# A change to a kernel

A Trainium2 kernel in Tile for eight cores. Each change is traced through the code before it is run; then its result is given, and at the end why.

## The inputs

From the reference program:

~~~python
kernel_name = 'mk_cond_seq_d1_seqx_r2_dfc1d5'
~~~

The reference program's inputs, by name, type and shape, before any split over the cores:

~~~text
x: bfloat16 [64, 128, 1024]
cond_2048: bfloat16 [64, 1024]
L0_cond_W_ada: bfloat16 [2048, 1024]
L0_cond_b_ada: bfloat16 [2048]
L0_cond_Wq: bfloat16 [1024, 1024]
L0_cond_Wkd: bfloat16 [256, 1024]
L0_cond_Wku: bfloat16 [256, 256]
L0_cond_Wvu: bfloat16 [256, 256]
L0_cond_Wo: bfloat16 [1024, 1024]
~~~

## The kernel

This version passes the check below.

~~~python
import numpy as np
import ml_dtypes
import concourse.bass as bass
from concourse import mybir
from concourse.libnrt import PhysicalAddress, get_dma_mask_from_physical, logical_to_physical_core_id
BF = mybir.dt.bfloat16
F32 = mybir.dt.float32
ACT = mybir.ActivationFunctionType
ALU = mybir.AluOpType
AX = mybir.AxisListType.X
GROUPS = [list(range(8))]
NB = 8
U = 2
EPS = 1e-05
def input_shard_spec():
    c8 = ("core_a", "core_b", "hbm")
    return {
        "x": (c8, None, None),
        "L0_cond_W_ada": (c8, None),
        "L0_cond_b_ada": (c8,),
        "L0_cond_Wq": (None, c8),
        "L0_cond_Wkd": (None, c8),
        "L0_cond_Wo": (c8, None),
    }
def _tables():
    bf = ml_dtypes.bfloat16
    freqs = 1.0 / np.float32(10000.0) ** (np.arange(0, 64, 2, dtype=np.float32) / np.float32(64))
    ang = np.arange(128, dtype=np.float32)[None, :] * freqs[:, None]
    cos = np.tile(np.cos(ang), (4, 1)).astype(bf)
    sin = np.tile(np.sin(ang), (4, 1)).astype(bf)
    neg = np.zeros((128, 4, 128), np.float32)
    for p in range(128):
        if p % 32 < 4:
            neg[p, p % 32, :] = -1.0
    return np.concatenate(
        [np.eye(128, dtype=np.float32).astype(bf), cos, sin, neg.reshape(128, 512).astype(bf)], axis=1
    )
def route(lg, node4):
    me = logical_to_physical_core_id(lg, node4, trn_type="TRN2")
    to = logical_to_physical_core_id(lg - lg % 8, node4, trn_type="TRN2")
    pa = PhysicalAddress.from_phys(to)
    return get_dma_mask_from_physical(me, to), pa.pnc, pa.rid
def kernel(tc, ins, outs):
    nc = tc.nc
    x, cond = ins["x"], ins["cond_2048"]
    w_ada, b_ada = ins["L0_cond_W_ada"], ins["L0_cond_b_ada"]
    wq, wkd = ins["L0_cond_Wq"], ins["L0_cond_Wkd"]
    wku, wvu, wo = ins["L0_cond_Wku"], ins["L0_cond_Wvu"], ins["L0_cond_Wo"]
    out = outs[0]
    tab_d = nc.inline_tensor(_tables())
    with (
        tc.sbuf_pool(name="const", bufs=1) as cp,
        tc.sbuf_pool(name="work", bufs=2) as wp,
        tc.tile_pool(name="psQ", bufs=1, space=bass.MemoryType.PSUM) as psQ,
        tc.tile_pool(name="psO", bufs=1, space=bass.MemoryType.PSUM) as psO,
        tc.tile_pool(name="dram", bufs=1, space=bass.MemoryType.DRAM) as dp,
    ):
        sp_cm = tc.sbuf_pool(name="stage", bufs=1)
        sp = sp_cm.__enter__()
        rank0 = nc.sync.partition_id() == 0
        def bank(pool, tag):
            return lambda shape, dt=F32: pool.tile(shape, dt, name=tag, tag=tag)
        q0, q1, o0, o1 = bank(psQ, "q0"), bank(psQ, "q1"), bank(psO, "o0"), bank(psO, "o1")
        flip = dict(q=0, o=0)
        def qmm(shape, dt=F32):
            flip["q"] ^= 1
            return (q1, q0)[flip["q"]](shape, dt)
        def omm(shape, dt=F32):
            flip["o"] ^= 1
            return (o1, o0)[flip["o"]](shape, dt)
        psP_cm = tc.tile_pool(name="psP", bufs=4, space=bass.MemoryType.PSUM)
        psP = psP_cm.__enter__()
        def pmm(shape, dt=F32):
            return psP.tile(shape, dt, name="pp", tag="pp")
        def smm(shape, dt=F32):
            return psS.tile(shape, dt, name="S", tag="S")
        tab = cp.tile([128, 896], BF, name="tab")
        ident_t = cp.tile([128, 128], BF, name="ident")
        ident = ident_t[:]
        negsel = tab[:, 256:768].rearrange("p (j s) -> p j s", j=4)
        ones = cp.tile([128, 64], BF, name="ones")
        epst = cp.tile([128, 1], F32, name="epst")
        cond_s = sp.tile([128, 512], BF, name="cond_s")
        ada_s = sp.tile([128, 2, 1024], BF, name="ada_s")
        b_s = sp.tile([1, 256], BF, name="b_s")
        wq_s = sp.tile([128, 8, 128], BF, name="wq_s")
        wq_mine = [sp.tile([128, n], BF, name=f"wq_mine{i}") for i, n in enumerate((256, 256, 512))]
        wkd_s = sp.tile([128, 2, 128], BF, name="wkd_s")
        wkd_mine = sp.tile([128, 256], BF, name="wkd_mine")
        wku_s = sp.tile([128, 2, 256], BF, name="wku_s")
        wvu_s = sp.tile([128, 2, 256], BF, name="wvu_s")
        wo_s = sp.tile([128, 1024], BF, name="wo_s")
        xs = [cp.tile([128, 1024], BF, name=f"x{b}") for b in range(NB)]
        zw = cp.tile([128, 128], BF, name="zw")
        nc.vector.memset(zw[:], 0.0)
        nc.scalar.dma_start(out=ident, in_=tab_d[:, 0:128])
        nc.sync.dma_start(out=cond_s[:], in_=cond[:, :].rearrange("b (h k) -> (b h) k", h=2))
        nc.sync.dma_start(out=ada_s[:, 0], in_=w_ada[0:128, :])
        nc.scalar.dma_start(out=ada_s[:, 1], in_=w_ada[128:256, :])
        nc.scalar.preload_act_table_set("natural_log_exp_and_others")
        nc.sync.dma_start(out=b_s[:], in_=b_ada[:].rearrange("(o k) -> o k", o=1))
        nc.sync.dma_start(out=xs[0][:], in_=x[0, :, :])
        nc.sync.dma_start(out=wq_s[:], in_=wq[:, :].rearrange("(p r) k -> p r k", r=8))
        nc.sync.dma_start(out=wkd_s[:], in_=wkd[:, :].rearrange("(p r) k -> p r k", r=2))
        nc.sync.dma_start(out=xs[1][:], in_=x[1, :, :])
        nc.sync.dma_start(out=wku_s[:], in_=wku[:, :].rearrange("(r p) k -> p r k", p=128))
        nc.sync.dma_start(out=wvu_s[:], in_=wvu[:, :].rearrange("(r p) k -> p r k", p=128))
        nc.gpsimd.memset(ones[:], 1.0)
        nc.gpsimd.memset(epst[:], EPS)
        mtz = []
        for i in range(2):
            z = cp.tile([128, 128], BF, name=f"mtz{i}")
            nc.gpsimd.memset(z[:], 0.0)
            mtz.append(z)
        man = tc.manual_schedule(engines={mybir.EngineType.PE, mybir.EngineType.DVE, mybir.EngineType.Activation})
        man.__enter__()
        def tp8(dst, src):
            for kc in range(8):
                nc.tensor.transpose(dst[:, kc * 128 : kc * 128 + 128], src[:, kc * 128 : kc * 128 + 128], ident)
        condT = sp.tile([128, 8, 64], BF, name="condT")
        adaT = [sp.tile([128, 8, 128], BF, name=f"adaT{r}") for r in range(2)]
        warm_ps = pmm([128, 512])
        def warm(n):
            for i in range(n):
                nc.tensor.matmul(warm_ps[:, 0:128], lhsT=zw[:], rhs=zw[:], start=True, stop=True)
        warm(24)
        t = pmm([128, 1024], BF)
        for kk in range(4):
            nc.tensor.transpose(t[:, kk * 128 : kk * 128 + 128], cond_s[:, kk * 128 : kk * 128 + 128], ident)
        nc.vector.tensor_copy(
            condT[:].rearrange("p (h k) b -> p k b h", h=2), t[:, 0:512].rearrange("p (k b h) -> p k b h", k=4, h=2)
        )
        pr = pmm([128, 512])
        for r in range(2):
            for hh in range(2):
                t = (pmm if r == 0 else omm)([128, 1024], BF)
                for kk in range(4):
                    kc = hh * 4 + kk
                    nc.tensor.transpose(t[:, kk * 128 : kk * 128 + 128], ada_s[:, r, kc * 128 : kc * 128 + 128], ident)
                dst = adaT[r][:, hh * 4 : hh * 4 + 4, :]
                tv = t[:, 0:512].rearrange("p (k o) -> p k o", k=4)
                if hh == 0:
                    nc.scalar.copy(dst, tv)
                elif r == 0:
                    nc.vector.tensor_copy(dst, tv)
                else:
                    for i in (0, 2):
                        nc.vector.tensor_copy(dst[:, i : i + 2], tv[:, i : i + 2])
        for r in range(2):
            o = pr[:, r * 64 : r * 64 + 64]
            nc.tensor.matmul(o, lhsT=b_s[:, r * 128 : r * 128 + 128], rhs=ones[0:1, 0:64], start=True, stop=False)
            for kc in range(8):
                nc.tensor.matmul(o, lhsT=adaT[r][:, kc, :], rhs=condT[:, kc, :], start=False, stop=(kc == 7))
        proj = cp.tile([128, 8, 2, 8], F32, name="proj")
        mod = cp.tile([128, 8, 2, 8], F32, name="mod")
        nc.scalar.copy(proj[:].rearrange("p s r b -> p r s b"), pr[:, 0:128].rearrange("p (r s b) -> p r s b", r=2, s=8))
        wkt = pmm([128, 512])
        for r in range(2):
            nc.tensor.matmul(
                wkt[:, 0:256].rearrange("p (o r) -> p o r", r=2)[:, :, r], lhsT=wkd_s[:, r, :], rhs=ident, start=True, stop=True
            )
        wqt = [pmm([128, 512]), qmm([128, 512])]
        idv = ident.rearrange("p (g jf a) -> p g jf a", g=4, jf=8)
        for r in range(8):
            for h in range(2):
                ov = wqt[h][:].rearrange("p (jf g a r) -> p g jf a r", jf=4, g=4, a=4)
                nc.tensor.matmul(ov[:, :, :, :, r], lhsT=wq_s[:, r, :], rhs=idv[:, :, 4 * h : 4 * h + 4, :], start=True, stop=True)
        xhs, hTs, Q, B, lnt = {}, {}, {}, {}, {}
        def bn_half(b, s, end=True):
            if s == 0:
                st = wp.tile([128, 2, 6], F32, name="st", bufs=3)
                mv = wp.tile([128, 2], F32, name="mv", bufs=3)
                rs = wp.tile([128, 1], F32, name="rs", bufs=3)
                lnt[b] = mv, rs, st
            mv, rs, st = lnt[b]
            nc.vector.bn_stats(st[:, s, :], xs[b][:, s * 512 : s * 512 + 512])
            return bn_end(b) if s == 1 and end else None
        def bn_end(b):
            mv, rs, st = lnt[b]
            return nc.vector.bn_aggr(mv[:], st[:])
        def bn(b):
            bn_half(b, 0)
            return bn_half(b, 1)
        def rstd(b):
            mv, rs, _ = lnt[b]
            nc.scalar.activation(rs[:], mv[:, 1:2], ACT.Ln, bias=epst[:])
            nc.scalar.activation(rs[:], rs[:], ACT.Exp, scale=-0.5)
        def xhat(b):
            mv, rs, _ = lnt.pop(b)
            xh = xhs[b] = wp.tile([128, 1024], BF, name="xh", bufs=3)
            nc.vector.tensor_scalar(xh[:], xs[b][:], mv[:, 0:1], rs[:], op0=ALU.subtract, op1=ALU.mult)
        nc.scalar.copy(wkd_mine[:], wkt[:, 0:256])
        bn(0)
        nc.scalar.copy(wq_mine[0][:], wqt[0][:, 0:256])
        rstd(0)
        nc.scalar.copy(wq_mine[1][:], wqt[0][:, 256:512])
        gate = nc.scalar.copy(wq_mine[2][:], wqt[1][:])
        modw = mod[:].rearrange("p s r b -> p s (r b)")
        wqT = [cp.tile([128, 8, n, 128], BF, name=f"wqT{i}") for i, n in enumerate((2, 2, 4))]
        wkdT = cp.tile([128, 8, 256], BF, name="wkdT")
        gat = [(wkdT[:], wkd_mine)] + [(w[:].rearrange("p r c m -> p r (c m)"), m) for w, m in zip(wqT, wq_mine)]
        with tc.collective(replica_groups=GROUPS, shared_outs=[modw] + [d for d, _ in gat], sems=5) as cc:
            inc = cc.remote_dma_broadcast_einops(
                modw, proj[:].rearrange("p s r b -> p s (r b)"), remote_sem=cc.sems[0], rearrange="R P S F -> S P R F"
            )
            incs = [
                cc.remote_dma_broadcast_einops(d, m[:], remote_sem=cc.sems[1 + h], repeat="R p f -> S p R f")
                for h, (d, m) in enumerate(gat)
            ]
            cc.wait_inc(cc.sems[0], inc, acquire=[modw])
            for h, (d, _) in enumerate(gat):
                cc.wait_inc(cc.sems[1 + h], incs[h], acquire=[d])
        def late_load(out, in_, after):
            ld = nc.sync.dma_start(out=out, in_=in_)
            tc.add_manual_dep(
                ld.ins, after.ins.name,
                mybir.DependencyInfo(mybir.DependencyClass.Sync, mybir.DependencyReason.DATA), reason="exchange first",
            )
        warm(8)
        late_load(tab[:, 0:256], tab_d[:, 128:384], gate)
        late_load(xs[2][:], x[2, :, :], gate)
        late_load(wo_s[:], wo[:, :], gate)
        late_load(tab[:, 256:768], tab_d[:, 384:896], gate)
        for b in range(3, NB):
            late_load(xs[b][:], x[b, :, :], gate)
        wkuT = cp.tile([128, 2, 2, 4, 32], BF, name="wkuT")
        wvuT = cp.tile([128, 2, 256], BF, name="wvuT")
        woT = cp.tile([128, 8, 8, 128], BF, name="woT")
        modf = mod[:].rearrange("p R r b -> p (R r) b")
        modA = cp.tile([128, 8, 8], F32, name="modA")
        modB = modf[:, 8:16, :]
        def wkv_prep():
            t = pmm([128, 1024], BF)[:]
            for r in range(2):
                for c in range(2):
                    lo = (c * 2 + r) * 128
                    nc.tensor.transpose(t[:, lo : lo + 128], wku_s[:, r, c * 128 : c * 128 + 128], ident)
                    nc.tensor.transpose(t[:, 512 + lo : 640 + lo], wvu_s[:, r, c * 128 : c * 128 + 128], ident)
            def evac():
                for c in range(2):
                    nc.scalar.copy(
                        wkuT[:, c].rearrange("p f g i -> p g f i"),
                        t[:, c * 256 : c * 256 + 256].rearrange("p (g f i) -> p g f i", g=4, f=2),
                    )
                nc.scalar.copy(wvuT[:], t[:, 512:1024].rearrange("p (c o) -> p c o", c=2))
            return evac
        wo_mine = sp.tile([128, 8, 128], BF, name="wo_mine")
        wop = sp.tile([128, 8, 4, 32], BF, name="wop")
        def wo_perm():
            wv = wo_s[:].rearrange("p (g j f i) -> p f j g i", g=4, j=4, f=2)
            for f in range(2):
                nc.gpsimd.tensor_copy(wop[:, f * 4 : f * 4 + 4], wv[:, f])
        def wo_gather():
            t = omm([128, 1024], BF)
            tp8(t, wop[:].rearrange("p c g i -> p (c g i)"))
            nc.scalar.copy(wo_mine[:], t[:].rearrange("p (c n) -> p c n", c=8))
            dst = woT[:].rearrange("p r c n -> p r (c n)")
            with tc.collective(replica_groups=GROUPS, shared_outs=[dst], sems=1) as cc:
                inc = cc.remote_dma_broadcast_einops(
                    dst, wo_mine[:].rearrange("p c n -> p (c n)"), remote_sem=cc.sems[0], repeat="R p f -> S p R f"
                )
                cc.wait_inc(cc.sems[0], inc, acquire=[dst])
        def tr_pe1(b, mk):
            hTs[b] = wp.tile([128, 8, 128], BF, name="hT")
            t = mk([128, 1024], BF)
            tp8(t, xhs[b][:])
            return t
        def tr_mod1(b, t):
            for kc in range(8):
                nc.scalar.activation(
                    hTs[b][:, kc, :], t[:, kc * 128 : kc * 128 + 128], ACT.Identity,
                    scale=modA[:, kc, b : b + 1], bias=modB[:, kc, b : b + 1],
                )
        def tr(b, mk=qmm):
            tr_mod1(b, tr_pe1(b, mk))
        def tr_pe(b, mk, cut=4):
            hTs[b] = wp.tile([128, 8, 128], BF, name="hT")
            ts = [mk([128, 1024], BF), mk([128, 1024], BF)]
            for kc in range(8):
                i, k = (0, kc) if kc < cut else (1, kc - cut)
                nc.tensor.transpose(ts[i][:, k * 128 : k * 128 + 128], xhs[b][:, kc * 128 : kc * 128 + 128], ident)
            return ts
        def tr_mod(b, ts, cut=4):
            for kc in range(8):
                i, k = (0, kc) if kc < cut else (1, kc - cut)
                src, dst = ts[i][:, k * 128 : k * 128 + 128], hTs[b][:, kc, :]
                if i == 0:
                    nc.vector.tensor_scalar(dst, src, modA[:, kc, b : b + 1], modB[:, kc, b : b + 1], op0=ALU.mult, op1=ALU.add)
                else:
                    nc.scalar.activation(dst, src, ACT.Identity, scale=modA[:, kc, b : b + 1], bias=modB[:, kc, b : b + 1])
        def q_mm(b, h, jj, mk=qmm):
            alloc(b)
            if jj == 0:
                qps[b, h] = mk([128, 512])
            w = wqT[jj] if h == 0 else wqT[2][:, :, 2 * jj : 2 * jj + 2]
            for f in range(2):
                c0 = (f * 2 + jj) * 128
                for kc in range(8):
                    nc.tensor.matmul(
                        qps[b, h][:, c0 : c0 + 128], lhsT=w[:, kc, f, :], rhs=hTs[b][:, kc, :], start=(kc == 0), stop=(kc == 7)
                    )
            if jj == 1:
                nc.scalar.copy(Q[b]["q"][:, :, 2 * h : 2 * h + 2, :], qps.pop((b, h))[:].rearrange("p (f j t) -> p f j t", f=2, j=2))
        qps = {}
        def q_j(b, h, mk=qmm):
            q_mm(b, h, 0, mk), q_mm(b, h, 1)
        def kd(b, mk):
            alloc(b)
            ps = mk([128, 512])
            for r in range(2):
                for kc in range(8):
                    nc.tensor.matmul(
                        ps[:, r * 128 : r * 128 + 128], lhsT=wkdT[:, kc, r * 128 : r * 128 + 128],
                        rhs=hTs[b][:, kc, :], start=(kc == 0), stop=(kc == 7),
                    )
            nc.scalar.copy(Q[b]["ckv"][:], ps[:, 0:256].rearrange("p (r t) -> p r t", r=2))
        def alloc(b):
            if b in Q:
                return
            Q[b] = dict(
                q=wp.tile([128, 2, 5, 128], BF, name="q_s", bufs=3),
                ckv=wp.tile([128, 2, 128], BF, name="ckv"),
                v=wp.tile([128, 256], BF, name="v_s", bufs=3),
                c=wp.tile([128, 2, 5, 128], BF, name="cq", bufs=3),
                s=wp.tile([128, 2, 5, 128], BF, name="sq", bufs=3),
                r=wp.tile([128, 2, 5, 128], BF, name="qr", bufs=3),
            )
        def kv(b, mk=qmm):
            ckv = Q[b]["ckv"]
            ps = mk([128, 512])
            for f in range(2):
                for c in range(2):
                    nc.tensor.matmul(
                        ps[:, f * 128 : f * 128 + 128], lhsT=wkuT[:, c, f].rearrange("p g i -> p (g i)"),
                        rhs=ckv[:, c, :], start=(c == 0), stop=(c == 1),
                    )
            for c in range(2):
                nc.tensor.matmul(ps[:, 256:512], lhsT=ckv[:, c, :], rhs=wvuT[:, c, :], start=(c == 0), stop=(c == 1))
            nc.scalar.copy(Q[b]["q"][:, :, 4, :], ps[:, 0:256].rearrange("p (f t) -> p f t", f=2))
            nc.scalar.copy(Q[b]["v"][:], ps[:, 256:512])
        def rope(b, lo, hi):
            q, c, s_, r = (Q[b][k][:, :, lo:hi] for k in "qcsr")
            cosb = tab[:, 0:128].unsqueeze(1).unsqueeze(1).to_broadcast([128, 2, hi - lo, 128])
            sinb = tab[:, 128:256].unsqueeze(1).unsqueeze(1).to_broadcast([128, 2, hi - lo, 128])
            nc.vector.tensor_tensor(c, q, cosb, op=ALU.mult)
            nc.vector.tensor_tensor(s_, q, sinb, op=ALU.mult)
            nc.vector.tensor_tensor(r[:, 0], c[:, 0], s_[:, 1], op=ALU.subtract)
            nc.vector.tensor_tensor(r[:, 1], c[:, 1], s_[:, 0], op=ALU.add)
        def sc(b):
            qr = Q[b]["r"]
            S = smm([128, 4, 4, 128])
            for j in range(4):
                for f in range(2):
                    for g in range(4):
                        p = slice(32 * g, 32 * g + 32)
                        nc.tensor.matmul(
                            S[:, g, j, :], lhsT=qr[p, f, j, :], rhs=qr[p, f, 4, :],
                            start=(f == 0), stop=(f == 1), tile_position=(32 * g, 0),
                        )
            mz = mtz[b % 2]
            nc.vector.reduce_max(mz[:].rearrange("p (g j) -> p g j", g=4)[:, :, 0:4], S[:], axis=AX)
        def mtr(b, mk):
            t = mk([128, 1024], BF)
            nc.tensor.transpose(t[:, 0:128], mtz[b % 2][:], ident)
            mT = B[b, "m"] = wp.tile([128, 128], BF, name="mT")
            nc.vector.tensor_copy(mT[:], t[:, 0:128])
        def stx(b):
            qr, mT = Q[b]["r"], B[b, "m"]
            ST = smm([128, 4, 4, 128])
            for f in range(2):
                for g in range(4):
                    p = slice(32 * g, 32 * g + 32)
                    nc.tensor.matmul(
                        ST[:, g].rearrange("p j t -> p (j t)"), lhsT=qr[p, f, 4, :],
                        rhs=qr[p, f, 0:4, :].rearrange("p j t -> p (j t)"),
                        start=(f == 0), stop=(f == 1), tile_position=(32 * g, 0),
                    )
            for j in range(4):
                for g in range(4):
                    p = slice(32 * g, 32 * g + 32)
                    nc.tensor.matmul(
                        ST[:, g, j, :], lhsT=negsel[p, j, :], rhs=mT[p, :],
                        start=False, stop=(j == 3), tile_position=(32 * g, 0), skip_group_check=True,
                    )
            P = B[b, "P"] = wp.tile([128, 4, 512], BF, name="P")
            STf = ST[:].rearrange("p g j t -> p g (j t)")
            for cs in (slice(0, 256), slice(256, 512)) if b == NB - 1 else (slice(0, 512),):
                nc.scalar.activation(P[:, :, cs], STf[:, :, cs], ACT.Exp, scale=0.125)
        def pv(b):
            v_s, P = Q[b]["v"], B[b, "P"]
            sums = smm([128, 4, 512])[:, 0] if b == NB - 2 else o0([128, 512])[:]
            for g in range(4):
                nc.tensor.matmul(
                    sums[32 * g : 32 * g + 32], lhsT=ones[:, 0:32], rhs=P[:, g, :],
                    start=True, stop=True, tile_position=(0, 32 * g),
                )
            Ys = [mk([128, 512])[:] for mk in (q0, q1)]
            for dh in range(2):
                for g in range(4):
                    nc.tensor.matmul(
                        Ys[dh][32 * g : 32 * g + 32, :], lhsT=v_s[:, g * 64 + dh * 32 : g * 64 + dh * 32 + 32],
                        rhs=P[:, g, :], start=True, stop=True, tile_position=(0, 32 * g),
                    )
            lns = wp.tile([128, 512], F32, name="lns")
            nc.scalar.activation(lns[:], sums, ACT.Ln)
            nc.scalar.activation(lns[:], lns[:], ACT.Exp, scale=-1.0)
            yT = B[b, "y"] = wp.tile([128, 2, 4, 128], BF, name="yT", bufs=3)
            for dh in range(2):
                nc.vector.tensor_tensor(yT[:, dh].rearrange("p j t -> p (j t)"), Ys[dh], lns[:], op=ALU.mult)
        def pv_half(b, h):
            v_s, P = Q[b]["v"], B[b, "P"]
            if h == 0:
                B[b, "y"] = wp.tile([128, 2, 4, 128], BF, name="yT", bufs=3)
                B[b, "l"] = wp.tile([128, 512], F32, name="lns")
                sm, Y = q0([128, 512])[:, 0:256], q1([128, 512])
                y0, y1 = Y[:, 0:256], Y[:, 256:512]
            else:
                sm, Y = o1([128, 512])[:, 0:256], smm([128, 4, 512])
                y0, y1 = Y[:, 0, 0:256], Y[:, 1, 0:256]
            cs = slice(256 * h, 256 * h + 256)
            for dst, lh in ((sm, lambda g: ones[:, 0:32]), (y0, lambda g: v_s[:, g * 64 : g * 64 + 32]), (y1, lambda g: v_s[:, g * 64 + 32 : g * 64 + 64])):
                for g in range(4):
                    nc.tensor.matmul(
                        dst[32 * g : 32 * g + 32, :], lhsT=lh(g), rhs=P[:, g, cs], start=True, stop=True, tile_position=(0, 32 * g)
                    )
            B[b, "h", h] = sm, y0, y1
        def norm_half(b, h):
            sm, y0, y1 = B[b, "h", h]
            cs = slice(256 * h, 256 * h + 256)
            lns = B[b, "l"][:, cs]
            nc.scalar.activation(lns, sm, ACT.Ln)
            nc.scalar.activation(lns, lns, ACT.Exp, scale=-1.0)
            for dh, y in enumerate((y0, y1)):
                nc.vector.tensor_tensor(B[b, "y"][:, dh, 2 * h : 2 * h + 2].rearrange("p j t -> p (j t)"), y, lns, op=ALU.mult)
        ots = {}
        ops = {}
        def o_mm(b, n, mk):
            yT = B[b, "y"]
            ops[b, n] = mk([128, 512])
            for k in range(8):
                dh, j = k % 2, k // 2
                nc.tensor.matmul(
                    ops[b, n][:], lhsT=yT[:, dh, j, :], rhs=woT[:, 4 * n : 4 * n + 4, dh * 4 + j, :],
                    start=(k == 0), stop=(k == 7),
                )
        def o_fin(b, n):
            if n == 0:
                ots[b] = wp.tile([128, 1024], BF, name="ot", bufs=NB)
            cs = slice(n * 512, n * 512 + 512)
            nc.vector.tensor_tensor(ots[b][:, cs], ops.pop((b, n))[:], xs[b][:, cs], op=ALU.add)
            if b in SPLIT:
                send(b, n * 512, n * 512 + 512)
            elif n == 1:
                send(b, 0, 1024)
        def o(b, n, mk):
            o_mm(b, n, mk)
            o_fin(b, n)
        def o_quarter(b, q, mk, act=False):
            if b not in ots:
                ots[b] = wp.tile([128, 1024], BF, name="ot", bufs=NB)
            yT, ps = B[b, "y"], mk([128, 512])[:, 0:256]
            def mm(lo, hi):
                for k in range(lo, hi):
                    dh, j = k // 2 % 2, k // 4 * 2 + k % 2
                    nc.tensor.matmul(
                        ps, lhsT=yT[:, dh, j, :], rhs=woT[:, 2 * q : 2 * q + 2, dh * 4 + j, :],
                        start=(k == 0), stop=(k == 7 and not act),
                    )
                if act and hi == 8:
                    nc.tensor.matmul(ps, lhsT=ident, rhs=xs[b][:, q * 256 : q * 256 + 256], start=False, stop=True)
            def fin():
                cs = slice(q * 256, q * 256 + 256)
                if act:
                    nc.scalar.copy(ots[b][:, cs], ps)
                else:
                    nc.vector.tensor_tensor(ots[b][:, cs], ps, xs[b][:, cs], op=ALU.add)
                send_own(b, cs.start, cs.stop)
                send_rest(b, cs.start)
            return mm, fin
        SPLIT = (NB - 4, NB - 3, NB - 2, NB - 1)
        HBM = 4
        recvs = {}
        def recv_make(rp):
            for b in range(NB):
                t = (
                    dp.tile([7, 128, 1024], BF, name=f"recv{b}")[:] if b < HBM
                    else rp.tile([128, 7, 1024], BF, name=f"recv{b}")[:].rearrange("p r d -> r p d")
                )
                quarters = (0, 256, 512, 768, 1024)
                cuts = {NB - 1: quarters, NB - 2: quarters, NB - 3: (0, 512, 768, 1024)}.get(b, (0, 512, 1024) if b in SPLIT else (0, 1024))
                for lo, hi in zip(cuts, cuts[1:]):
                    recvs[b, lo] = (len(recvs), t[:, :, lo:hi])
        outv = out[:, :, :].rearrange("(r b) t d -> b r t d", b=NB)
        def send_own(b, lo, hi):
            nc.sync.dma_start(out=out[b, :, lo:hi], in_=ots[b][:, lo:hi], cond=rank0, cond_hint=True)
        def send_rest(b, lo):
            k, recv = recvs[b, lo]
            src = ots[b][:, lo : lo + recv.shape[2]]
            full = recv if b < HBM else recv.rearrange("r p d -> p r d")
            for arm in tc.SwitchCoreId([mybir.EngineType.Pool], n=256):
                rank = arm.logical % 8
                if rank == 0:
                    gc.wait_entry_barrier(synchronizes=[full])
                    tot = sum(bin(route(arm.logical + r, arm.node_id_4)[0]).count("1") for r in range(1, 8))
                    gc.wait_inc(gc.sems[k], tot, acquire=[full])
                else:
                    mask, pid, rid = route(arm.logical, arm.node_id_4)
                    done = gc.sems[len(recvs) + (bin(mask).count("1") == 16)] if b in SPLIT else None
                    gc.remote_dma(
                        recv[rank - 1], src, remote_sem=gc.sems[k], local_sem=done, pid=pid, routing_id=rid, dma_engine_mask=mask
                    )
                    if done is not None:
                        last = k == len(recvs) - 1
                        gc.wait_inc(done, bin(mask).count("1"), acquire_for_writing=[src], block_collective=last)
        def send_out(b, lo, hi):
            _, recv = recvs[b, lo]
            if b < HBM:
                nc.sync.dma_start(out=outv[b, 1:8, :, lo:hi], in_=recv, cond=rank0, cond_hint=True)
            else:
                nc.sync.dma_start(
                    out=outv[b, 1:8, :, lo:hi].rearrange("r t d -> t r d"), in_=recv.rearrange("r p d -> p r d"), cond=rank0, cond_hint=True
                )
        def send(b, lo, hi):
            send_own(b, lo, hi), send_rest(b, lo), send_out(b, lo, hi)
        def mods(b, ts, cut):
            for kc in (0, 4, 1, 5, 2, 6, 3, 7):
                i, k = (0, kc) if kc < 4 else (1, kc - 4)
                src, dst = ts[i][:, k * 128 : k * 128 + 128], hTs[b][:, kc, :]
                if i == 0:
                    nc.vector.tensor_scalar(dst, src, modA[:, kc, b : b + 1], modB[:, kc, b : b + 1], op0=ALU.mult, op1=ALU.add)
                else:
                    nc.scalar.activation(dst, src, ACT.Identity, scale=modA[:, kc, b : b + 1], bias=modB[:, kc, b : b + 1])
        def kd_mm(b, mk):
            alloc(b)
            ps = [mk([128, 512]) for _ in range(2)]
            for n, kc in enumerate((0, 4, 1, 5, 2, 6, 3, 7)):
                for r in range(2):
                    nc.tensor.matmul(
                        ps[r][:, 0:128], lhsT=wkdT[:, kc, r * 128 : r * 128 + 128], rhs=hTs[b][:, kc, :], start=(n == 0), stop=(n == 7)
                    )
            return ps
        turn = [1, 0]
        def kd_copy(b, ps):
            for r in range(2):
                nc.scalar.copy(Q[b]["ckv"][:, r, :], ps[r][:, 0:128])
        bn(1)
        xhat(0)
        wkv_evac = wkv_prep()
        t0 = tr_pe(0, omm)
        rstd(1)
        nc.vector.tensor_scalar_add(modA[:], modf[:, 0:8, :], 1.0)
        xhat(1)
        t1 = tr_pe(1, pmm)
        warm(4)
        mods(0, t0, 4)
        k0 = kd_mm(0, lambda sh: (pmm, qmm)[turn.pop()](sh))
        mods(1, t1, 4)
        kd_copy(0, k0)
        k1 = kd_mm(1, omm)
        q_mm(0, 0, 0)
        kd_copy(1, k1)
        wkv_evac()
        q_mm(0, 0, 1)
        psP_cm.__exit__(None, None, None)
        psS_cm = tc.tile_pool(name="psS", bufs=1, space=bass.MemoryType.PSUM)
        psS = psS_cm.__enter__()
        wo_perm()
        rope(0, 0, 2)
        kv(0, omm)
        rope(0, 4, 5)
        q_mm(1, 0, 0)
        bn(2)
        q_j(0, 1)
        rope(0, 2, 4)
        rstd(2), xhat(2)
        q_mm(1, 0, 1)
        kv(1)
        wo_gather()
        sp_cm.__exit__(None, None, None)
        rp_cm = tc.sbuf_pool(name="recv", bufs=1)
        recv_make(rp_cm.__enter__())
        gcm = tc.collective(
            replica_groups=GROUPS,
            shared_outs=[r if r.space == bass.MemoryType.DRAM else r.rearrange("r p d -> p r d") for _, r in recvs.values()],
            sems=len(recvs) + 2, alternate_barrier_sems=True,
        )
        gc = gcm.__enter__()
        for b in range(NB):
            last = b == NB - 1
            sc(b)
            if b == 0:
                tr(2, omm)
                q_j(1, 1)
                bn_half(3, 0)
                mtr(b, q1)
                bn_half(3, 1)
                stx(b)
                rope(1, 0, 5)
                rstd(3), xhat(3)
                q_j(2, 0, q1)
                pv(b)
                continue
            if b < NB - 2:
                tr(b + 2, o1)
            if not last:
                kd(b + 1, o0)
                if b > 1:
                    q_j(b + 1, 0, q0)
                rope(b + 1, 0, 2)
            if b < NB - 2:
                if b > 1:
                    q_j(b + 1, 1, q1), kv(b + 1, o1)
                else:
                    q_j(b + 1, 1, q0), kv(b + 1, o1)
                mtr(b, o0)
                stx(b)
                rope(b + 1, 2, 5)
                if b + 3 < NB:
                    bn(b + 3)
                    rstd(b + 3)
                o(b - 1, 0, o0)
                if b + 3 < NB:
                    xhat(b + 3)
                o(b - 1, 1, o1)
                pv(b)
            elif not last:
                o_mm(b - 1, 0, o1)
                mtr(b, o0)
                o_fin(b - 1, 0)
                stx(b)
                q_j(b + 1, 1, q1), kv(b + 1, o0)
                rope(b + 1, 2, 5)
                pv(b)
                for q in (2, 3):
                    a = o_quarter(b - 1, q, (o1, o0)[q - 2], act=(q == 2))
                    a[0](0, 8), a[1]()
                send_out(b - 1, 512, 768)
            else:
                for q in range(2):
                    a = o_quarter(b - 1, q, (o1, o0)[q], act=True)
                    a[0](0, 8), a[1]()
                    send_out(*((b - 2, 768, 1024) if q == 0 else (b - 1, 0, 256)))
                a, c = o_quarter(b - 1, 2, o1), o_quarter(b - 1, 3, o0, act=True)
                a[0](0, 1)
                mtr(b, q1)
                stx(b)
                a[0](1, 8), c[0](0, 2)
                pv_half(b, 0)
                a[1]()
                send_out(b - 1, 256, 512)
                norm_half(b, 0)
                c[0](2, 4)
                pv_half(b, 1)
                c[0](4, 8)
                norm_half(b, 1)
                send_out(b - 1, 512, 768)
                c[1]()
        qs = [o_quarter(NB - 1, q, mk) for q, mk in enumerate((o1, q0, q1, o0))]
        qs[0][0](0, 4), qs[1][0](0, 3)
        qs[0][0](4, 8), qs[0][1]()
        send_out(NB - 2, 768, 1024)
        qs[1][0](3, 8), qs[1][1]()
        qs[2][0](0, 8), qs[2][1]()
        send_out(NB - 1, 0, 256)
        qs[3][0](0, 8), qs[3][1]()
        for q in range(1, 4):
            send_out(NB - 1, q * 256, q * 256 + 256)
        gcm.__exit__(None, None, None)
        rp_cm.__exit__(None, None, None)
        psS_cm.__exit__(None, None, None)
        man.__exit__(None, None, None)
~~~

## The check

Each version is built for the chip and then run in the instruction-level simulator with its race detector on. The run must end, and the outputs must be finite and agree with the reference within bounds. A version can fail by a data race, a semaphore race, a deadlock, NaN or inf, wrong values, a read of memory that it has not written, or a refusal by the build. The simulator fills memory that was never written with NaN and refuses most reads of bytes that still belong to an earlier tile. Tile gives a tile its slot at its first write; tiles of one tag take their slots in the order in which the code first writes them, while other ready work may be reordered; a deadlock over slots is found when the kernel is built.

## Change 1, to the kernel above

~~~diff
--- before.py
+++ after.py
@@ -574,7 +574,7 @@
         rope(0, 2, 4)
         rstd(2), xhat(2)
         q_mm(1, 0, 1)
-        kv(1)
+        kv(1, omm)
         wo_gather()
         sp_cm.__exit__(None, None, None)
         rp_cm = tc.sbuf_pool(name="recv", bufs=1)
@@ -596,14 +596,16 @@
                 bn_half(3, 1)
                 stx(b)
                 rope(1, 0, 5)
+                q_j(2, 0, o1)
                 rstd(3), xhat(3)
-                q_j(2, 0, q1)
                 pv(b)
                 continue
-            if b < NB - 2:
+            if 1 < b < NB - 2:
                 tr(b + 2, o1)
             if not last:
                 kd(b + 1, o0)
+            if b == 1:
+                tr(3, o1)
                 if b > 1:
                     q_j(b + 1, 0, q0)
                 rope(b + 1, 0, 2)
@@ -611,7 +613,7 @@
                 if b > 1:
                     q_j(b + 1, 1, q1), kv(b + 1, o1)
                 else:
-                    q_j(b + 1, 1, q0), kv(b + 1, o1)
+                    q_j(b + 1, 1, q0), kv(b + 1, q1)
                 mtr(b, o0)
                 stx(b)
                 rope(b + 1, 2, 5)
~~~

### Trace

1. The diff in order.
   - Hunk 1: `kv(1)` becomes `kv(1, omm)`. The PSUM tag moves from the q pair to the o pair, and the o flip shifts for later `omm` calls.
   - Hunk 2a: in trip 0, `q_j(2, 0, ...)` moves before `rstd(3), xhat(3)` and from tag q1 to o1.
   - Hunk 2b: `tr(b + 2, o1)` is limited to `1 < b < NB - 2`. A new `if b == 1:` with `tr(3, o1)` is placed after `kd(b + 1, o0)`, and the unchanged lines below it keep their 16-space indent.
   - Hunk 3: for b = 1, `kv(b + 1, o1)` becomes `kv(b + 1, q1)`.

2. Hunk 1, flips. The `omm` calls run: adaT r=1 takes o0, o1; `tr_pe(0, omm)` o0, o1; `kd_mm(1, omm)` o0, o1; `kv(0, omm)` o0. So `kv(1, omm)` takes o1, `wo_gather` takes o0 and `tr(2, omm)` takes o1. Does any of these wait on a tile whose last reader is issued later? The readers of `kv(1)` are two `nc.scalar.copy` inside the function, those of `wo_gather` one copy, those of `tr(2)` eight activations; all stand before the next tile of the tag. It closes. On the q side, the default `q_j(1, 1)` now takes q1 instead of q0. The q1 tile before it, from `q_mm(1, 0, 0)`, is copied in `q_mm(1, 0, 1)`, which stands earlier.

3. Hunk 2a. `q_j(2, 0, o1)` follows `tr(2, omm)` on o1. `tr_mod1` has read that tile and written `hTs[2]` by then, so operands exist. Its copy fills `Q[2]["q"][:, :, 0:2, :]`. `pv(0)` uses o0, q0 and q1; q1 was last held by `mtr(b, q1)`, read by its `tensor_copy`. Nothing cycles.

4. Trip b = 1. Order: `sc(1)`, `kd(2, o0)`, `tr(3, o1)`, `rope(2, 0, 2)`, `q_j(2, 1, q0)`, `kv(2, q1)`, `mtr(1, o0)`. The nested `if b > 1` is false, which is right, since `q_j(2, 0, o1)` ran in trip 0. `hTs[3]` takes the slot of `hTs[1]`, last read by `q_j(1, 1)` in trip 0. `kd(2)` reads `hTs[2]`, still live in the other slot. The q0 and q1 tiles from `pv(0)` are read by its vector multiplies. Trip 1 closes.

5. Trip b = 2, by the new block structure. `tr(4, o1)` and `kd(3, o0)` run. Do `q_j(b + 1, 0, q0)` and `rope(b + 1, 0, 2)` still run? Both lines are indented under `if b == 1:`, which is now their enclosing block. With b = 2 the block is skipped, and inside it `b > 1` can never be true. So `q_j(3, 0, q0)` and `rope(3, 0, 2)` are never issued; no other line calls them for b = 3.

6. What trip 2 does write for batch 3. `q_j(3, 1, q1)` copies into heads 2:4 of `Q[3]["q"]`, `kv(3, o1)` into head 4, and `rope(3, 2, 5)` writes `Q[3]["r"][:, :, 2:5]`. Heads 0 and 1 of both `q` and `r` receive no write. The PSUM tags still drain: q1 is copied and o1 is copied, so the missing calls remove work without leaving a waiter.

7. Trip b = 3: `sc(3)` runs `lhsT=qr[p, f, j, :]` for j from 0 with `qr = Q[3]["r"]`. Who holds bytes of heads 0 and 1? Tag `qr` has `bufs=3`. `Q[0]["r"]`, `Q[1]["r"]` and `Q[2]["r"]` take the three slots, so the tile of batch 3 takes the slot of batch 0, after `stx(0)` released it. Heads 2:5 are newly written; heads 0:2 hold batch 0's rotated queries, bytes that still belong to an earlier tile. The simulator refuses that read.

8. Remaining places. Trips 4 to 6 repeat the omission for batches 5 to 7, and batch 4 loses it in trip 3. `o_quarter`, the sends and the semaphores are untouched. No new operand changes engine or dtype; o1 and q1 tiles are one bank each, as the Trainium skill's PSUM page bounds a matmul output.

9. Weighing. The tag moves drain in program order, so no slot cycle appears at build. The certain fault is the missing write of heads 0 and 1 for batch 3, met at the first matmuls of `sc(3)` on every schedule. Finite stale numbers would give wrong values only if the read were allowed, and it is refused first. Forecast: a read of another tile's data.

Verdict before the run: it reads memory that it has not written, or goes out of bounds (chance of passing: 2 in 100).

### Result

The version read memory that it had not written, or went out of bounds.

~~~text
concourse.bass_interp.WorkerFailure: Worker process crashed during simulation: 1 (exit code 1), 2 (exit code 1), 3 (exit code 1), 4 (exit code 1), 5 (exit code 1), 6 (exit code 1), 7 (exit code 1), 8 (exit code 1)
Worker 1 raised RuntimeError: Attempt to read data for sbuf tensor qr_1358 (id: 109) accessed memory that's potentially conflicting with
- qr_378 (line 326, id: 63)
(The other workers' errors are in this exception's `raised`, and on stderr.)
~~~

## Trying a fix

Steps 5 and 7 found this fault: in Worker 1's message `qr_1358` is the tile being read, likely batch 3's in `sc(3)`, and `qr_378` the conflicting one, likely batch 0's. Nesting `if b == 1:` under `if not last:` restores the query calls for batches 3 to 7.

~~~diff
--- before.py
+++ after.py
@@ -605,6 +605,6 @@
             if not last:
                 kd(b + 1, o0)
-            if b == 1:
-                tr(3, o1)
+                if b == 1:
+                    tr(3, o1)
                 if b > 1:
                     q_j(b + 1, 0, q0)
~~~

With `tr(3, o1)` alone under the nested test, trips 2 to 6 issue `q_j(b + 1, 0, q0)` and `rope(b + 1, 0, 2)` again, so every head of `q` and `r` is written before `sc`. Trip 1 keeps the moved order and tags. The remaining risk is a slot cycle over o1 or q1; each earlier tile's last reader stands before the next first write, and no allocation grows. A pass is likely. Chance of passing: 93 in 100.

The patched version passed the check.

The pass confirms that the patched version builds and that the refused read is gone; a chip did not run it. The patch cures the fault: the missing calls are issued again, with no wait added. It gives up nothing of the change, since the moved `q_j(2, 0, o1)`, the later `tr(3, o1)` and the new tags stay. The hunks passed together, so none is proven alone.

## Why change 1 failed

The rule is the checker's: most reads of bytes that still belong to an earlier tile are refused, and the message shows this one refused. Before the change, `if not last:` owned `q_j(b + 1, 0, q0)` and `rope(b + 1, 0, 2)`, so heads 0 and 1 were written before each later `sc`. By the code a chip would be harmed too (not run): from batch 3 on, eight of the sixteen blocks `S[:, g, j, :]`, those at j = 0 and 1, would use an earlier batch's rotated queries.

The trace in hindsight. The forecast was right. Steps 5 to 7 decided it, and they hold: the block that owns the calls, the unwritten heads, and the reuse of a slot among three. The tag moves that steps 2 to 4 closed also stand in the patched version, so its pass settles them together in the simulator.

To carry over. When an edit inserts a conditional above unchanged lines, recheck by indentation which block now owns each of them, and for a middle trip list which parts of each rotated tile are still written before the first read.
